# Tensor-engine order of the per-chunk attention outputs, the last attention steps and the probability transposes around the large products, with matching moves of the routing work on VectorE

A Trainium2 kernel in raw Bass, reviewed for correctness before it was run.

## The reference

~~~python
import numpy as np
import jax
import jax.numpy as jnp
def _softmax(x, axis=-1):
    return jax.nn.softmax(x, axis=axis)
def _gelu(x):
    return jax.nn.gelu(x, approximate=True)
def _silu(x):
    return jax.nn.silu(x)
def _sigmoid(x):
    return jax.nn.sigmoid(x)
def _layernorm(x, axis=-1, eps=1e-05):
    m = jnp.mean(x, axis=axis, keepdims=True)
    v = jnp.var(x, axis=axis, keepdims=True)
    return (x - m) / jnp.sqrt(v + eps)
def _scatter_add(tgt, idx, src, axis=0):
    return tgt.at[idx].add(src)
def _segment_sum(src, seg, n):
    return jax.ops.segment_sum(src, seg, n)
kernel_name = 'mk_prb_d1_jaxref_r8_e1c778'
def setup_inputs(seed: int=0):
    np.random.seed(seed)
    _w = jnp.asarray
    def _L0_attn_setup():
        import math
        import jax, jax.numpy as jnp
        import numpy as np
        B, L, HID = (2, 256, 256)
        H = 16
        D = HID // H
        EPS = 1e-06
        ROPE_BASE = 10000.0
        BETA_MIN, BETA_MAX = (0.8, 0.9995)
        def _rope_cache(seq_len, dim):
            half = dim // 2
            inv_freq = 1.0 / ROPE_BASE ** (jnp.arange(half, dtype=jnp.float32) / float(half))
            t = jnp.arange(seq_len, dtype=jnp.float32)
            freqs = t[:, None] * inv_freq[None, :]
            return (jnp.cos(freqs), jnp.sin(freqs))
        def _apply_rope(x, cos, sin):
            half = x.shape[-1] // 2
            xe, xo = (x[..., :half], x[..., half:])
            c = cos[None, None]
            s = sin[None, None]
            return jnp.concatenate([xe * c - xo * s, xe * s + xo * c], axis=-1)
        def _deltanet(x, Wq, Wk, Wv, Wg, bg, Wo, bo):
            Bb, Ll, _ = x.shape
            split = lambda t: t.reshape(Bb, Ll, H, D).transpose(0, 2, 1, 3)
            q = split(x @ Wq)
            k = split(x @ Wk)
            v = split(x @ Wv)
            cos, sin = _rope_cache(Ll, D)
            q = _apply_rope(q, cos, sin)
            k = _apply_rope(k, cos, sin)
            beta = jax.nn.sigmoid(x @ Wg + bg)
            beta = jnp.clip(beta, BETA_MIN, BETA_MAX).transpose(0, 2, 1)
            phi_q = jax.nn.elu(q) + 1.0
            phi_k = jax.nn.elu(k) + 1.0
            pq = phi_q.transpose(2, 0, 1, 3)
            pk = phi_k.transpose(2, 0, 1, 3)
            vt = v.transpose(2, 0, 1, 3)
            bt = beta.transpose(2, 0, 1)
            S0 = jnp.zeros((Bb, H, D, D), jnp.float32)
            z0 = jnp.zeros((Bb, H, D), jnp.float32)
            def step(carry, inp):
                S, z = carry
                pq_t, pk_t, v_t, b_t = inp
                S = S * b_t[..., None, None] + pk_t[..., :, None] * v_t[..., None, :]
                z = z * b_t[..., None] + pk_t
                numer = jnp.einsum('bhd,bhde->bhe', pq_t, S)
                denom = jnp.sum(pq_t * z, axis=-1, keepdims=True) + EPS
                return ((S, z), numer / denom)
            (_, _), y = jax.lax.scan(step, (S0, z0), (pq, pk, vt, bt))
            y = y.transpose(1, 0, 2, 3).reshape(Bb, Ll, HID)
            return y @ Wo + bo
        key = jax.random.key(seed)
        ks = jax.random.split(key, 6)
        sc = 1.0 / math.sqrt(HID)
        return {'x': jax.random.normal(ks[0], (B, L, HID), jnp.float32), 'Wq': jax.random.normal(ks[1], (HID, HID), jnp.float32) * sc, 'Wk': jax.random.normal(ks[2], (HID, HID), jnp.float32) * sc, 'Wv': jax.random.normal(ks[3], (HID, HID), jnp.float32) * sc, 'Wg': jax.random.normal(ks[4], (HID, H), jnp.float32) * sc, 'bg': jnp.full((H,), math.log(0.98 / (1.0 - 0.98)), jnp.float32), 'Wo': jax.random.normal(ks[5], (HID, HID), jnp.float32) * sc, 'bo': jnp.zeros((HID,), jnp.float32)}
    _L0_attn_in = _L0_attn_setup()
    def _L0_ffn_setup():
        import jax, jax.numpy as jnp
        import numpy as np
        HIDDEN = 256
        INTER = 1024
        RETRIEVAL = 128
        NUM_EXPERTS = 512
        NUM_KEYS = 64
        TOP_K = 8
        B, S = (4, 256)
        key = jax.random.key(seed)
        ks = jax.random.split(key, 8)
        sc = 0.02
        return {'hidden_states': jax.random.normal(ks[0], (B, S, HIDDEN), jnp.float32), 'W_q': jax.random.normal(ks[1], (HIDDEN, RETRIEVAL), jnp.float32) * sc, 'keys': jax.random.normal(ks[2], (2, RETRIEVAL // 2, NUM_KEYS), jnp.float32) * sc, 'down_embed': jax.random.normal(ks[3], (NUM_EXPERTS, HIDDEN), jnp.float32) * sc, 'up_embed': jax.random.normal(ks[4], (NUM_EXPERTS, HIDDEN), jnp.float32) * sc, 'gate_w': jax.random.normal(ks[5], (HIDDEN, INTER), jnp.float32) * sc, 'up_w': jax.random.normal(ks[6], (HIDDEN, INTER), jnp.float32) * sc, 'down_w': jax.random.normal(ks[7], (INTER, HIDDEN), jnp.float32) * sc}
    _L0_ffn_in = _L0_ffn_setup()
    _d = {'L0_attn_x': _L0_attn_in['x'], 'L0_attn_Wq': _L0_attn_in['Wq'], 'L0_attn_Wk': _L0_attn_in['Wk'], 'L0_attn_Wv': _L0_attn_in['Wv'], 'L0_attn_Wg': _L0_attn_in['Wg'], 'L0_attn_bg': _L0_attn_in['bg'], 'L0_attn_Wo': _L0_attn_in['Wo'], 'L0_attn_bo': _L0_attn_in['bo'], 'L0_ffn_W_q': _L0_ffn_in['W_q'], 'L0_ffn_keys': _L0_ffn_in['keys'], 'L0_ffn_down_embed': _L0_ffn_in['down_embed'], 'L0_ffn_up_embed': _L0_ffn_in['up_embed'], 'L0_ffn_gate_w': _L0_ffn_in['gate_w'], 'L0_ffn_up_w': _L0_ffn_in['up_w'], 'L0_ffn_down_w': _L0_ffn_in['down_w']}
    _x0 = _d['L0_attn_x']
    _d['L0_attn_x'] = jax.random.normal(jax.random.fold_in(jax.random.key(seed), 1), (1, 1024, 256), dtype=_x0.dtype)
    del _x0
    return _d
def reference(L0_attn_x, L0_attn_Wq, L0_attn_Wk, L0_attn_Wv, L0_attn_Wg, L0_attn_bg, L0_attn_Wo, L0_attn_bo, L0_ffn_W_q, L0_ffn_keys, L0_ffn_down_embed, L0_ffn_up_embed, L0_ffn_gate_w, L0_ffn_up_w, L0_ffn_down_w):
    def _L0_attn_ref(x, Wq, Wk, Wv, Wg, bg, Wo, bo):
        import math
        import jax, jax.numpy as jnp
        import numpy as np
        B, L, HID = (2, 256, 256)
        H = 16
        D = HID // H
        EPS = 1e-06
        ROPE_BASE = 10000.0
        BETA_MIN, BETA_MAX = (0.8, 0.9995)
        def _rope_cache(seq_len, dim):
            half = dim // 2
            inv_freq = 1.0 / ROPE_BASE ** (jnp.arange(half, dtype=jnp.float32) / float(half))
            t = jnp.arange(seq_len, dtype=jnp.float32)
            freqs = t[:, None] * inv_freq[None, :]
            return (jnp.cos(freqs), jnp.sin(freqs))
        def _apply_rope(x, cos, sin):
            half = x.shape[-1] // 2
            xe, xo = (x[..., :half], x[..., half:])
            c = cos[None, None]
            s = sin[None, None]
            return jnp.concatenate([xe * c - xo * s, xe * s + xo * c], axis=-1)
        def _deltanet(x, Wq, Wk, Wv, Wg, bg, Wo, bo):
            Bb, Ll, _ = x.shape
            split = lambda t: t.reshape(Bb, Ll, H, D).transpose(0, 2, 1, 3)
            q = split(x @ Wq)
            k = split(x @ Wk)
            v = split(x @ Wv)
            cos, sin = _rope_cache(Ll, D)
            q = _apply_rope(q, cos, sin)
            k = _apply_rope(k, cos, sin)
            beta = jax.nn.sigmoid(x @ Wg + bg)
            beta = jnp.clip(beta, BETA_MIN, BETA_MAX).transpose(0, 2, 1)
            phi_q = jax.nn.elu(q) + 1.0
            phi_k = jax.nn.elu(k) + 1.0
            pq = phi_q.transpose(2, 0, 1, 3)
            pk = phi_k.transpose(2, 0, 1, 3)
            vt = v.transpose(2, 0, 1, 3)
            bt = beta.transpose(2, 0, 1)
            S0 = jnp.zeros((Bb, H, D, D), jnp.float32)
            z0 = jnp.zeros((Bb, H, D), jnp.float32)
            def step(carry, inp):
                S, z = carry
                pq_t, pk_t, v_t, b_t = inp
                S = S * b_t[..., None, None] + pk_t[..., :, None] * v_t[..., None, :]
                z = z * b_t[..., None] + pk_t
                numer = jnp.einsum('bhd,bhde->bhe', pq_t, S)
                denom = jnp.sum(pq_t * z, axis=-1, keepdims=True) + EPS
                return ((S, z), numer / denom)
            (_, _), y = jax.lax.scan(step, (S0, z0), (pq, pk, vt, bt))
            y = y.transpose(1, 0, 2, 3).reshape(Bb, Ll, HID)
            return y @ Wo + bo
        return _deltanet(x, Wq, Wk, Wv, Wg, bg, Wo, bo)
    def _L0_ffn_ref(hidden_states, W_q, keys, down_embed, up_embed, gate_w, up_w, down_w):
        import jax, jax.numpy as jnp
        import numpy as np
        HIDDEN = 256
        INTER = 1024
        RETRIEVAL = 128
        NUM_EXPERTS = 512
        NUM_KEYS = 64
        TOP_K = 8
        B, S = (4, 256)
        b, s, h = hidden_states.shape
        n = b * s
        queries = (hidden_states @ W_q).reshape(2, n, RETRIEVAL // 2)
        routing = jnp.einsum('tnd,tdk->tnk', queries, keys)
        scores2, idx2 = jax.lax.top_k(routing, TOP_K)
        sx, sy = (scores2[0], scores2[1])
        ix, iy = (idx2[0], idx2[1])
        all_scores = (sx[:, :, None] + sy[:, None, :]).reshape(n, TOP_K * TOP_K)
        all_idx = (ix[:, :, None] * NUM_KEYS + iy[:, None, :]).reshape(n, TOP_K * TOP_K)
        scores, pk = jax.lax.top_k(all_scores, TOP_K)
        indices = jnp.take_along_axis(all_idx, pk, axis=-1)
        de = down_embed[indices]
        ue = up_embed[indices]
        x = hidden_states.reshape(n, h)
        ew = jnp.einsum('nh,nkh->nk', x, de)
        ew = jax.nn.silu(ew) * jax.nn.softmax(scores, axis=-1)
        experts_states = jnp.einsum('nk,nkh->nh', ew, ue).reshape(b, s, h)
        mlp = jax.nn.silu(x @ gate_w) * (x @ up_w) @ down_w
        return mlp.reshape(b, s, h) + experts_states
    x = L0_attn_x
    xn = _layernorm(x, axis=-1)
    x = x + _L0_attn_ref(xn, L0_attn_Wq, L0_attn_Wk, L0_attn_Wv, L0_attn_Wg, L0_attn_bg, L0_attn_Wo, L0_attn_bo) + _L0_ffn_ref(xn, L0_ffn_W_q, L0_ffn_keys, L0_ffn_down_embed, L0_ffn_up_embed, L0_ffn_gate_w, L0_ffn_up_w, L0_ffn_down_w)
    return x
_drawn_inputs = setup_inputs
def setup_inputs(seed=0):
    import zlib
    import numpy as np
    out = dict(_drawn_inputs(seed))
    spreads = {'L0_attn_bg': (3.891820192337036, 0.2), 'L0_attn_bo': (0.0, 0.1)}
    factors = {'L0_attn_Wq': 3.138,
     'L0_attn_Wg': 2.992,
     'L0_ffn_W_q': 8.0,
     'L0_ffn_keys': 8.0,
     'L0_ffn_down_embed': 8.0,
     'L0_ffn_up_embed': 8.0}
    for name, (base, spread) in spreads.items():
        noise = np.random.default_rng([zlib.crc32(name.encode()), seed]).standard_normal(out[name].shape)
        drawn = base * np.exp(spread * noise) if base else spread * noise
        out[name] = jnp.asarray(drawn.astype(out[name].dtype))
    for name, factor in factors.items():
        out[name] = (out[name] * factor).astype(out[name].dtype)
    return out
~~~

## The kernel before

This version passed the check below.

Parts that the change does not touch are left out, as marked.

~~~python
from contextlib import ExitStack
import concourse.bass as bass
from concourse import mybir
F32 = mybir.dt.float32
F32R = mybir.dt.float32r
BF16 = mybir.dt.bfloat16
U32 = mybir.dt.uint32
ALU = mybir.AluOpType
ACT = mybir.ActivationFunctionType
AX = mybir.AxisListType
P = 128
N_TOK = 1024
HID = 256
KC = HID // P
NT = N_TOK // P
NG = NT
HEADS = 16
D = HID // HEADS
E1 = D + 1
HG = 2
HPG = HEADS // HG
INTER = 1024
MC = INTER // P
NEXP = 512
EC = NEXP // P
NKEY = 64
TOPK = 8
NXI = NEXP // NKEY
EPS_DEN = 1e-6
EPS_LN = 1e-5
BETA_MIN, BETA_MAX = 0.8, 0.9995
MARK = -3.0e38
HALVES = 2
HT = N_TOK // HALVES
GPH = NG // HALVES
CPH = NT // HALVES
RANKED = 2
PIECES = 2 * MC + EC
HI, LO = 0, 1
PASSES = ((HI, HI), (HI, LO), (LO, HI))
CONST_PARTS = [("rankweight", TOPK), ("xno", NXI * TOPK), ("chunkcol", NT), ("ident", P), ("cos", NT * D), ("sin", NT * D),
# ... lines 42 to 48 left out
def build(nc, x, Wq, Wk, Wv, Wg, bg, Wo, bo, W_qr, keys, down_embed, up_embed, gate_w, up_w, down_w, consts, out):
# ... lines 50 to 55 left out
    with ExitStack() as ctx:
        def sb(name, shape, dt=F32):
            return ctx.enter_context(nc.sbuf_tensor(name, shape, dt))
        def sem(name):
            return ctx.enter_context(nc.semaphore(name))
        bank = [ctx.enter_context(nc.psum_tensor(f"bank{i}", [P, 512], F32)) for i in range(8)]
# ... lines 62 to 82 left out
        ROPES = 3
# ... lines 84 to 89 left out
        N_EARLY = KC * 2 * HID + KC * (HID + HEADS) + KC * P + 2 * 2 * NKEY
        early = sb("early", [P, N_EARLY])
        sc = early[:, 0:2048].rearrange("p (u s i n) -> p u s i n", u=2, s=2, i=4)
        WVG, WQR, KEYS, WQK = range(4)
        EARLY = ((KC, HID + HEADS), (KC, P), (2, 2 * NKEY), (KC, 2 * HID))
# ... lines 95 to 154 left out
        START = (4, 2)
# ... lines 156 to 172 left out
        S = {n: sem(n) for n in names}
# ... lines 174 to 177 left out
        PLACES = PIECES + GPH
# ... lines 179 to 256 left out
        def _(pool):
# ... lines 258 to 269 left out
            def key_scale(t):
                pool.wait_ge(S["phi_ready"], t + 1)
                pool.wait_ge(S["rdec_ready"], 1)
                kk = phi[:, t, HID:2 * HID].rearrange("p (h d) -> p h d", d=D)
                g.tensor_tensor(kk, kk, rdec[:, t].unsqueeze(2).broadcast_to([P, HEADS, D]), ALU.mult).then_inc(S["kp_ready"], 1)
            def tok_lo(c, unit):
                pool.wait_ge(S["tok_hi"], 4 * c + 2 * unit + 2)
                for which in range(2):
                    twice, hi, lo = tok_parts(c, unit, which)
                    g.tensor_tensor(lo, twice, hi.bitcast(F32), ALU.subtract).then_inc(S["tok_lo"], 1)
            def act_lo(u):
                pool.wait_ge(S["act_hi"], u + 1)
                g.tensor_tensor(act_p[:, LO, u % MC, :], sil[:, u % 2], act_p[:, HI, u % MC, :].bitcast(F32), ALU.subtract).then_inc(S["act_lo"], 1)
            def pair_sums():
                for side in range(2):
# ... lines 285 to 319 left out
            at = slice(early_at(WQR), early_at(WQK))
            g.tensor_tensor(early_p[:, LO, at], early[:, at], early_p[:, HI, at].bitcast(F32), ALU.subtract).then_inc(S["route_w_lo"], 1)
            pool.wait_ge(S["early_hi"], 1)
            at_v = slice(early_at(WVG), early_at(WVG + 1))
            g.tensor_tensor(early_p[:, LO, at_v], early[:, at_v], early_p[:, HI, at_v].bitcast(F32), ALU.subtract).then_inc(S["v_w_lo"], 1)
            split_weights(pool, g, 0)
            split_weights(pool, g, 2)
# ... lines 327 to 340 left out
            for H in range(HALVES):
                for q in range(START[0] if H == 0 else 0, PIECES):
# ... lines 343 to 358 left out
                    if (H, q) in ((0, 15), (0, 19), (1, 1), (1, 3)):
                        T = 2 * H + (q % 15 >= 3)
# ... lines 361 to 364 left out
        def _(act):
# ... lines 366 to 374 left out
            root(2)
            def early_hi(i, j, when, count, event):
                act.wait_ge(S[when], count)
                at = slice(early_at(i), early_at(j))
                a.activation(early_p[:, HI, at], early[:, at], ACT.Copy).then_inc(S[event], 1)
            def xnT_hi(g):
                act.wait_ge(S["xnT_done"], g + 1)
                a.activation(xnT[:, HI, :, group_cols(g)], bank[g % 3][:, 0:2 * P].rearrange("p (k n) -> p k n", k=KC), ACT.Copy).then_inc(S["xnT_hi"], 1)
            def qrT_hi(half):
                act.wait_ge(S["qr_done"], half + 1)
                a.activation(qrT[:, HI, half * 512:half * 512 + 512], bank[3 + half][:], ACT.Copy).then_inc(S["qrT_hi"], 1)
            def copy_route(half):
                act.wait_ge(S["route_done"], half + 1)
                a.activation(route[:, half].rearrange("p g n -> p (g n)"), bank[(5, 3)[half]][:], ACT.Copy).then_inc(S["route_ready"], 1)
            def copy_v(t):
                act.wait_ge(S["v_done"], t + 1)
                b = bank[6 + t % 2]
                a.activation(v1[:, t, :, 0:D], b[:, 0:HID].rearrange("p (h d) -> p h d", d=D), ACT.Copy).then_inc(S["v_ready"], 1)
                a.activation(beta[:, t * HEADS:(t + 1) * HEADS], b[:, HID:HID + HEADS], ACT.Copy).then_inc(S["z_ready"], 1)
            def weights_hi(w):
                _src, n, dst = staged[w]
                act.wait_ge(S[f"stage{w % 2}_in"], 16 * (w // 2 + 1))
                a.activation(dst[:, HI], stage[:, w % 2, 0:n], ACT.Copy).then_inc(S["stage_hi"], 1)
            def tok_hi(c, unit):
                act.wait_ge(S["kp_ready"], c + 1)
                if c >= 1:
                    act.wait_ge(S["t_done"], 4 * (c - 1) + 2 * unit + 2)
                for which in range(2):
                    twice, hi, _lo = tok_parts(c, unit, which)
                    a.activation(hi, twice, ACT.Copy).then_inc(S["tok_hi"], 1)
            def silu(u):
                act.wait_ge(S["gate_done"], u + 1)
                if u >= 2:
                    act.wait_ge(S["act_lo"], u - 1)
                a.activation(sil[:, u % 2], place_bank(gate_place(u))[:], ACT.Silu).then_inc(S["silu_ready"], 1)
            def copy_round(c, r):
                act.wait_ge(S["t_done"], 4 * c + r + 1)
# ... lines 412 to 416 left out
            def act_hi(u):
                act.wait_ge(S["mlp_ready"], u + 1)
                a.activation(act_p[:, HI, u % MC, :], sil[:, u % 2], ACT.Copy).then_inc(S["act_hi"], 1)
            xnT_hi(0)
            xnT_hi(1)
# ... lines 422 to 449 left out
            for k in range(KC):
                act.wait_ge(S["deT_done"], k + 1)
                a.activation(deT[:, HI, k], bank[(4, 5)[k]][:], ACT.Copy).then_inc(S["deT_hi"], 1)
            weights_hi(3)
            def features(t):
# ... lines 455 to 474 left out
            def copy_qT(c):
                act.wait_ge(S["qT_done"], c)
                a.activation(qT, bank[7][:, 0:HID].rearrange("p (k n) -> p k n", k=HG), ACT.Copy).then_inc(S["qT_ready"], 1)
            def yT_hi(c):
                act.wait_ge(S["yT_done"], c + 1)
                at = (c % CPH) * P
                a.activation(yT[:, HI, :, at:at + P], bank[7][:, 0:HID].rearrange("p (k n) -> p k n", k=HG), ACT.Copy).then_inc(S["yT_hi"], 1)
            def coef_hi(g):
                act.wait_ge(S["coefprod_ready"], g + 1)
                if g % GPH >= 2:
                    act.wait_ge(S["fin_done"], g - 1)
                a.activation(coef[:, g % 2, HI], hT[:, :, group_cols(g, HT)], ACT.Copy).then_inc(S["coef_hi"], 1)
            def attention(H, q):
                for c, step in steps(H, q):
                    if step == 0:
# ... lines 490 to 499 left out
            for H in range(HALVES):
                for q in range(START[0] if H == 0 else 0, PIECES):
                    if q < 2 * MC and q % 2 == 0:
                        silu(H * MC + q // 2)
                    elif q >= 2 * MC:
                        v = H * EC + q - 2 * MC
                        act.wait_ge(S["h_done"], v + 1)
                        if v == 0:
                            act.wait_ge(S["psel_ready"], 1)
                            act.wait_ge(S["rowsum_ready"], 1)
                        if v == 2:
                            act.wait_ge(S["yrank_steps"], 4 * (NG // RANKED))
                        a.activation(hT[:, v % EC, :], place_bank(h_place(v))[:], ACT.Silu).then_inc(S["h_ready"], 1)
                    if (H, q) != (0, START[0]):
                        attention(H, q)
                    if q < 2 * MC and q % 2 == 1:
                        act_hi(H * MC + q // 2)
                    if H == 0 and q in (4, 6, 8, 10):
                        weights_hi(2 + q // 2)
                attention(H, PIECES)
                for i in range(GPH):
                    coef_hi(H * GPH + i)
                    attention(H, PIECES + i + 1)
        @block.tensor
        def _(pe):
            t_ = nc.tensor
            def product(out_, pairs_):
                n = len(pairs_) * len(PASSES)
                i = 0
                for lhs, rhs in pairs_:
                    for a, b in PASSES:
                        mm = t_.matmul(out_, lhs(a), rhs(b), start=i == 0, stop=i == n - 1)
                        i += 1
                return mm
            def gate_or_up(u, w_p, n, event):
                m, half = u % MC, u // MC
                if u == 0:
                    pe.wait_ge(S["xnT_lo"], NG)
                    for w in ((0, 1) if w_p is gate_p else (2, 3)):
                        wait_split(pe, w)
                wait_place_free(pe, n)
                product(place_bank(n)[:], [(lambda s, k=k: w_p[:, s, k, m * P:(m + 1) * P], lambda s, k=k: xnT[:, s, k, half * HT:(half + 1) * HT])
                                           for k in range(KC)]).then_inc(S[event], 1)
            PRELUDE = {t: (u, w_p, gate_place(u) + i, ("gate_done", "up_done")[i])
                       for t, (u, i, w_p) in zip((3, 4, 5, 6), ((0, 0, gate_p), (0, 1, up_p), (1, 0, gate_p), (1, 1, up_p)))}
            pe.wait_ge(S["identr_ready"], 1)
            def transpose_xn(g):
                pe.wait_ge(S["xn_ready"], g + 1)
                if g >= 3:
                    pe.wait_ge(S["xnT_lo"], g - 2)
                for k in range(KC):
                    mm = t_.transpose(bank[g % 3][:, k * P:(k + 1) * P], xn[:, g % 2, k * P:(k + 1) * P], ident)
                mm.then_inc(S["xnT_done"], 1)
            def queries(half):
                pe.wait_ge(S["route_w_lo"], 1)
                pe.wait_ge(S["xnT_lo"], 4 * half + 4)
                product(bank[3 + half][:], [(lambda s, k=k: early_w(WQR, s)[:, k, :], lambda s, k=k: xnT[:, s, k, half * 512:half * 512 + 512])
                                            for k in range(KC)]).then_inc(S["qr_done"], 1)
            def routing(half):
                pe.wait_ge(S["qrT_lo"], half + 1)
                for i in range(4):
                    c = (4 * half + i) * P
                    mm = product(bank[(5, 3)[half]][:, i * P:(i + 1) * P], [(lambda s: qrT[:, s, c:c + P], lambda s: early_w(KEYS, s)[:, half, :])])
                mm.then_inc(S["route_done"], 1)
            def v_and_z(t):
                if t == 0:
# ... lines 566 to 570 left out
                product(bank[6 + t % 2][:, 0:HID + HEADS], [(lambda s, k=k: xnT[:, s, k, t * P:(t + 1) * P], lambda s, k=k: early_w(WVG, s)[:, k, :])
                                                            for k in range(KC)]).then_inc(S["v_done"], 1)
            for g in range(NG):
                transpose_xn(g)
# ... lines 575 to 588 left out
            for k in range(KC):
                for e in range(EC):
                    mm = t_.transpose(bank[(4, 5)[k]][:, e * P:(e + 1) * P], de_sb[:, e, k * P:(k + 1) * P], ident)
                mm.then_inc(S["deT_done"], 1)
            pe.wait_ge(S["qk_w_lo"], 1)
            pe.wait_ge(S["z_ready"], NT)
            for t in range(NT):
                if t >= 2:
                    pe.wait_ge(S["ropeAB_ready"], 2 * (t - 1))
                product(bank[6 + t % 2][:], [(lambda s, k=k: xnT[:, s, k, t * P:(t + 1) * P], lambda s, k=k: early_w(WQK, s)[:, k, :])
                                             for k in range(KC)]).then_inc(S["qk_done"], 1)
                if t == 1:
                    pe.wait_ge(S["beta_ready"], 1)
                    t_.transpose(bank[3][:, 0:P], beta, ident).then_inc(S["betaT_done"], 1)
                if t in PRELUDE:
                    if t == 3:
                        pe.wait_ge(S["betaT_ready"], 1)
                    if t == 4:
                        pe.wait_ge(S["deT_lo"], 1)
                    gate_or_up(*PRELUDE[t])
                if t == 3:
                    pe.wait_ge(S["rdecT_ready"], 1)
                    pe.wait_ge(S["deT_lo"], KC)
                    t_.transpose(bank[5][:, 0:P], decT, ident).then_inc(S["rdec_done"], 1)
                    pe.wait_ge(S["consts_in"], 48)
                    for hg in range(HG):
                        mm = t_.matmul(bank[5][:, P + hg * NT:P + (hg + 1) * NT], con("headrows")[:, hg * P:(hg + 1) * P], endcol[:], start=True, stop=True)
                    mm.then_inc(S["enddec_done"], 1)
            def down_embed_products(v):
                e, half = v % EC, v // EC
                n = h_place(v)
                wait_place_free(pe, n)
                if v == 0:
                    pe.wait_ge(S["deT_lo"], KC)
                product(place_bank(n)[:], [(lambda s, k=k: deT[:, s, k, e * P:(e + 1) * P], lambda s, k=k: xnT[:, s, k, half * HT:(half + 1) * HT])
                                           for k in range(KC)]).then_inc(S["h_done"], 1)
            def transpose_round(c, r):
                pe.wait_ge(S["tok_lo"], 4 * c + 2 * (r // 2) + 2)
                if c == 0 and r == 0:
                    pe.wait_ge(S["rdec_ready"], 1)
                    pe.wait_ge(S["enddec_ready"], 1)
                if r % 2 == 1:
                    pe.wait_ge(S["t_ready_act"], 2 * c + r // 2 + 1)
                elif c >= 1 or r >= 2:
                    pe.wait_ge(S["t_ready_dve"], 2 * c + r // 2)
                for which in range(2):
                    for i in range(2):
                        h = 4 * r + 2 * i
                        mm = t_.matmul(bank[5][:, (2 * which + i) * P:(2 * which + i + 1) * P],
                                       qk_tok[:, which, h:h + 2, :, :].rearrange("p h s d -> p (h s d)"), identr[:], start=True, stop=True)
                mm.then_inc(S["t_done"], 1)
            def scores(c, unit):
                pe.wait_ge(S["t_ready_act"], 2 * c + unit + 1)
                pe.wait_ge(S["t_ready_dve"], 2 * c + unit + 1)
                n = 2 * c + unit
                if n >= 1:
                    pe.wait_ge(S["sc_ready"], 2 * n)
                else:
                    pe.wait_ge(S["silu_ready"], 1)
                    pe.wait_ge(S["mlp_ready"], 1)
                for i in range(4):
                    for odd in range(2):
# ... lines 651 to 653 left out
                        if i == 3:
                            mm.then_inc(S["s_done"], 1)
            def chunk_update(c):
                if c == 0:
                    pe.wait_ge(S["ropeAB_ready"], 2 * NT)
                else:
                    pe.wait_ge(S["y_ready"], c)
                for hg in range(HG):
                    mm = t_.matmul(bank[6][:, hg * HPG * E1:(hg + 1) * HPG * E1], phi[:, c, HID + hg * P:HID + (hg + 1) * P],
                                   v1[:, c, hg * HPG:(hg + 1) * HPG, :].rearrange("p h e -> p (h e)"), start=True, stop=True)
                mm.then_inc(S["u_done"], 1)
            def q_transposes(c):
                pe.wait_ge(S["yT_lo"], c)
                if c >= 2:
                    pe.wait_ge(S["y_done"], c)
                for k in range(HG):
                    mm = t_.transpose(bank[7][:, k * P:(k + 1) * P], phi[:, c, k * P:(k + 1) * P], ident)
                mm.then_inc(S["qT_done"], 1)
            def y_transposes(c):
                pe.wait_ge(S["y_ready"], c + 1)
                if c >= 1:
                    pe.wait_ge(S["qT_ready"], c)
                for k in range(HG):
                    mm = t_.transpose(bank[7][:, k * P:(k + 1) * P], y[:, k * HPG:(k + 1) * HPG, :].rearrange("p h d -> p (h d)"), ident)
                mm.then_inc(S["yT_done"], 1)
            def outputs(c):
                first = True
                if c >= 1:
                    pe.wait_ge(S["y_ready"], c)
                    pe.wait_ge(S["upd_ready"], 2 * min(c + 1, NT - 1))
                    pe.wait_ge(S["state_ready"], 2 * c)
                    pe.wait_ge(S["qT_ready"], c)
                    for hg in range(HG):
                        t_.matmul(bank[6][:, hg * HPG * E1:(hg + 1) * HPG * E1], qT[:, hg, :], state[:, hg, :], start=first, stop=False, skip_group_check=True)
                        first = False
                if c < NT - 1:
                    pe.wait_ge(S["upd_ready"], 2 * c + 2)
                pe.wait_ge(S["sc_ready"], 4 * c + 4)
                for h in range(HEADS):
                    unit, i, odd = h // HPG, (h % HPG) // 2, h % 2
                    mm = t_.matmul(bank[6][:, h * E1:(h + 1) * E1], sc[:, unit, odd, i, :], v1[:, c, h, :], start=first, stop=h == HEADS - 1, skip_group_check=True)
                    first = False
                mm.then_inc(S["y_done"], 1)
            def prob_transposes(g):
                pe.wait_ge(S["prob_ready"], g + 1)
                pe.wait_ge(S["beyond2_ready"], g // GPH + 1)
                if g % GPH >= 2:
                    pe.wait_ge(S["coefprod_ready"], g - 1)
                elif g % GPH == 0:
                    pe.wait_ge(S["sc_ready"], 4 * CPH * (g // GPH + 1))
                for e in range(EC):
                    mm = t_.transpose(bank[3 + g % 2][:, e * P:(e + 1) * P], prob[:, g % GPH, 2 * e:2 * e + 2, :].rearrange("p i j -> p (i j)"), ident)
                mm.then_inc(S["pT_done"], 1)
            def attention(H, q):
                for c, step in steps(H, q):
                    if step == 4:
                        scores(c, 1)
                        if c >= 1:
                            q_transposes(c)
                    if step == 5:
                        outputs(c)
                    if step == 6:
                        y_transposes(c)
                for c, step in steps(H, q):
                    if step in (0, 1, 3):
                        transpose_round(c, step)
                    if step == 2:
                        scores(c, 0)
                        transpose_round(c, 2)
                        if c < NT - 1:
                            chunk_update(c)
            transpose_round(0, 0)
            for H in range(HALVES):
                for q in range(START[0] if H == 0 else 0, PIECES):
                    if q < 2 * MC:
                        u = H * MC + q // 2
                        if q % 2 == 0:
                            gate_or_up(u, gate_p, gate_place(u), "gate_done")
                        else:
                            gate_or_up(u, up_p, gate_place(u) + 1, "up_done")
                    else:
                        down_embed_products(H * EC + q - 2 * MC)
                    if (H, q) != (0, START[0]):
                        attention(H, q)
                attention(H, PIECES)
                for g in range(H * GPH, (H + 1) * GPH):
                    n = fin_place(g)
                    o = place_bank(n)[:, 0:HID]
                    wait_place_free(pe, n)
                    pe.wait_ge(S["act_lo"], (H + 1) * MC)
                    gc = group_cols(g, HT)
                    if g == 0:
                        for w in (-2, -1):
                            wait_split(pe, len(staged) + w)
                    for m in range(MC):
                        for a, b in PASSES:
                            t_.matmul(o, act_p[:, a, m, gc], down_p[:, b, m, :], start=(m, a, b) == (0, HI, HI), stop=False)
                    if g == H * GPH:
                        prob_transposes(g)
                    if g + 1 < (H + 1) * GPH:
                        prob_transposes(g + 1)
                    attention(H, PIECES + g % GPH + 1)
                    pe.wait_ge(S["yT_lo"], 2 * (g // 2) + 2)
                    for k in range(HG):
                        for a, b in PASSES:
                            t_.matmul(o, yT[:, a, k, gc], wo_p[:, b, k, :], start=False, stop=False)
                    pe.wait_ge(S["coef_lo"], g + 1)
                    for e in range(EC):
                        for a, b in PASSES:
                            mm = t_.matmul(o, coef[:, g % 2, a, e, :], ue_p[:, b, e, :], start=False, stop=e == EC - 1 and (a, b) == PASSES[-1])
                    mm.then_inc(S["fin_done"], 1)
        @block.vector
        def _(dve):
            v = nc.vector
            def statistics(T):
                dve.wait_ge(S[f"x{T}_in"], 16)
                for g in (2 * T, 2 * T + 1):
                    v.bn_stats(stats[:, g, :], x_sb[:, g, :]).then_inc(S["stat_ready"], 1)
                for g in (2 * T, 2 * T + 1):
                    dve.wait_ge(S["stat_ready"], g + 1)
                    v.bn_aggr(mv[:, g, :], stats[:, g, :]).then_inc(S["aggr_ready"], 1)
                dve.wait_ge(S["aggr_ready"], 2 * T + 2)
                v.tensor_scalar(std[:, 2 * T:2 * T + 2], mv[:, 2 * T:2 * T + 2, 1], EPS_LN, None, ALU.add).then_inc(S["std_in"], 1)
            def xnT_lo(g):
                dve.wait_ge(S["xnT_hi"], g + 1)
# ... lines 779 to 802 left out
            at = slice(early_at(WQK), N_EARLY)
            v.tensor_tensor(early_p[:, LO, at], early[:, at], early_p[:, HI, at].bitcast(F32), ALU.subtract).then_inc(S["qk_w_lo"], 1)
            qrT_lo(0)
            qrT_lo(1)
# ... lines 807 to 819 left out
            b3 = beta.rearrange("p (t h) -> p t h", h=HEADS)
            v.tensor_tensor(b3, b3, bg_sb[:].unsqueeze(1).broadcast_to([P, NT, HEADS]), ALU.add).then_inc(S["zb_ready"], 1)
            def rope(t):
                dve.wait_ge(S["qk_done"], t + 1)
# ... lines 824 to 828 left out
                for z, w in ((ropeA[:, t % ROPES], "cos"), (phi[:, t], "sin")):
                    v.tensor_tensor(z.rearrange("p (h d) -> p h d", d=D), b,
                                    con(w)[:, t * D:(t + 1) * D].unsqueeze(1).broadcast_to([P, 2 * HEADS, D]), ALU.mult).then_inc(S["ropeAB_ready"], 1)
            def feature(t):
                dve.wait_ge(S["feat_in"], 2 * t + 2)
                v.scalar_tensor_tensor(phi[:, t, :], ropeA[:, t % ROPES], 1.0, phi[:, t], ALU.min, ALU.add).then_inc(S["phi_ready"], 1)
            def mlp(u):
                dve.wait_ge(S["silu_ready"], u + 1)
                dve.wait_ge(S["up_done"], u + 1)
                v.tensor_tensor(sil[:, u % 2], sil[:, u % 2], place_bank(gate_place(u) + 1)[:], ALU.mult).then_inc(S["mlp_ready"], 1)
            def choose_pairs():
                dve.wait_ge(S["pair_ready"], 1)
# ... lines 841 to 848 left out
            def count_pairs():
                dve.wait_ge(S["marked_ready"], NG)
                v.tensor_scalar(chosen, chosen, MARK, None, ALU.is_equal).then_inc(S["chosen_ready"], 1)
                dve.wait_ge(S["chosen_ready"], 1)
                v.tensor_reduce(rowcount[:], chosen.rearrange("p g (a b) -> p g a b", b=TOPK), AX.X, ALU.add).then_inc(S["rowcount_ready"], 1)
# ... lines 854 to 858 left out
            for t in range(NT):
# ... lines 860 to 865 left out
                if t == 0:
                    dve.wait_ge(S["zexp_ready"], 1)
                    v.tensor_scalar(beta, beta, 1.0, None, ALU.add).then_inc(S["zden_ready"], 1)
                    dve.wait_ge(S["zden_ready"], 1)
                    v.reciprocal(beta, beta).then_inc(S["zrec_ready"], 1)
                    dve.wait_ge(S["zrec_ready"], 1)
                    v.tensor_scalar(beta, beta, BETA_MIN, BETA_MAX, ALU.max, ALU.min).then_inc(S["beta_ready"], 1)
                if t == 2:
# ... lines 874 to 877 left out
                    dve.wait_ge(S["decT_ready"], 1)
                    v.tensor_scalar(endcol[:], con("chunkcol"), decT[:, P - 1:P], None, ALU.mult).then_inc(S["endcol_ready"], 1)
                    dve.wait_ge(S["endcol_ready"], 1)
                    v.reciprocal(decT, decT).then_inc(S["rdecT_ready"], 1)
                if t == 1:
                    for k in range(KC):
                        dve.wait_ge(S["deT_hi"], k + 1)
                        v.tensor_tensor(deT[:, LO, k], bank[(4, 5)[k]][:], deT[:, HI, k].bitcast(F32), ALU.subtract).then_inc(S["deT_lo"], 1)
                if t == 2:
                    split_weights(dve, v, 3)
# ... lines 888 to 892 left out
            feature(NT - 1)
            def rank_y(n):
                gs = slice(n * RANKED, (n + 1) * RANKED)
                if n == 0:
# ... lines 897 to 911 left out
                v.tensor_tensor(yrank[:, gs, :].rearrange("p g j -> p (g j)"), ym[:, :, 0], ym[:, :, 1], ALU.add).then_inc(S["yrank_steps"], 1)
            def sums():
                dve.wait_ge(S["psel_ready"], 1)
                v.tensor_reduce(rowsum[:], pair.rearrange("p g (a b) -> p g a b", b=TOPK), AX.X, ALU.add).then_inc(S["rowsum_ready"], 1)
# ... lines 916 to 928 left out
                v.tensor_tensor(beyond1[:], beyond1[:], rtotal[:], ALU.mult).then_inc(S["beyond1_ready"], 1)
            def prob_mask(g):
                dve.wait_ge(S["xlimit_ready"], 1)
                dve.wait_ge(S["yrank_steps"], 4 * (g // RANKED + 1))
# ... lines 933 to 939 left out
            def copy_round(c, r):
# ... lines 941 to 943 left out
                v.tensor_copy(qk4[:, r], bank[5][:].rearrange("p (w i n) -> p w i n", w=2, i=2)).then_inc(S["t_ready_dve"], 1)
            def mask(c, unit):
                if unit == 0 and c >= 1:
                    dve.wait_ge(S["y_done"], c)
                for odd in range(2):
                    dve.wait_ge(S["s_done"], 4 * c + 2 * unit + odd + 1)
                    v.tensor_tensor(sc[:, unit, odd], bank[3 + odd][:].rearrange("p (i n) -> p i n", n=P),
                                    causal[:].unsqueeze(1).broadcast_to([P, 4, P]), ALU.mult).then_inc(S["sc_ready"], 1)
            def chunk_sum(c):
                dve.wait_ge(S["u_done"], c + 1)
# ... lines 954 to 956 left out
                for hg in range(HG):
                    v.scalar_tensor_tensor(upd[:, hg], bank[6][:, hg * HPG * E1:(hg + 1) * HPG * E1], enddec[:, hg, c:c + 1],
                                           headblock[:], ALU.mult, ALU.mult).then_inc(S["upd_ready"], 1)
            def advance_state(c):
                for hg in range(HG):
                    dve.wait_ge(S["upd_ready"], 2 * c + hg + 1)
                    if c == 0:
                        v.tensor_copy(state[:, hg], upd[:, hg]).then_inc(S["state_ready"], 1)
                    else:
                        v.scalar_tensor_tensor(state[:, hg], state[:, hg], enddec[:, hg, c:c + 1], upd[:, hg], ALU.mult, ALU.add).then_inc(S["state_ready"], 1)
            def normalise(c):
                yb = bank[6][:, 0:HEADS * E1].rearrange("p (h e) -> p h e", e=E1)
                dve.wait_ge(S["y_done"], c + 1)
                v.scalar_tensor_tensor(den[:], rdec[:, c, :], EPS_DEN, yb[:, :, D], ALU.mult, ALU.add).then_inc(S["den_ready"], 1)
                dve.wait_ge(S["den_ready"], c + 1)
# ... lines 972 to 975 left out
                if c >= 1:
                    dve.wait_ge(S["yT_done"], c)
                v.tensor_tensor(y, yb[:, :, 0:D], rden[:].unsqueeze(2).broadcast_to([P, HEADS, D]), ALU.mult).then_inc(S["y_ready"], 1)
            def yT_lo(c):
                dve.wait_ge(S["yT_hi"], c + 1)
# ... lines 981 to 987 left out
            def coef_product(g):
                dve.wait_ge(S["pT_done"], g + 1)
                dve.wait_ge(S["h_ready"], (g // GPH + 1) * EC)
                hg_ = hT[:, :, group_cols(g, HT)]
                v.tensor_tensor(hg_, bank[3 + g % 2][:].rearrange("p (e n) -> p e n", n=P), hg_, ALU.mult).then_inc(S["coefprod_ready"], 1)
            def coef_lo(g):
                dve.wait_ge(S["coef_hi"], g + 1)
                if g % GPH >= 2:
                    dve.wait_ge(S["fin_done"], g - 1)
                v.tensor_tensor(coef[:, g % 2, LO], hT[:, :, group_cols(g, HT)], coef[:, g % 2, HI].bitcast(F32), ALU.subtract).then_inc(S["coef_lo"], 1)
            def attention(H, q):
                for c, step in steps(H, q):
                    if step == 4:
                        mask(c, 1)
                    if step == 5:
                        normalise(c)
                        if c < NT - 1:
                            advance_state(c)
                    if step == 6:
                        yT_lo(c)
                for c, step in steps(H, q):
                    if step == 1:
                        copy_round(c, 1)
                    if step == 3:
                        copy_round(c, 3)
                    if step == 2:
                        mask(c, 0)
                        if c < NT - 1:
                            chunk_sum(c)
            for H in range(HALVES):
                for q in range(START[0] if H == 0 else 0, PIECES):
                    if q < 2 * MC and q % 2 == 1:
                        mlp(H * MC + q // 2)
                    if H == 0:
                        if q in (9, 12, 16, 17):
                            rank_y((9, 12, 16, 17).index(q))
                        if q == 13:
                            sums()
                    attention(H, q)
                    if H == 0:
                        if q == 4:
                            choose_pairs()
                        if q == 5:
                            count_pairs()
                        if q == 6:
                            match_x()
                        if q in (5, 7, 8, 11):
                            split_weights(dve, v, 4 + (5, 7, 8, 11).index(q))
                        if q in (13, 14, 15, 16):
                            prob_mask(q - 13)
                    elif q in (2, 4, 6, 8):
                        prob_mask(GPH + q // 2 - 1)
                attention(H, PIECES)
                dve.wait_ge(S["prob_ready"], (H + 1) * GPH)
                dve.wait_ge(S["beyond1_ready"], 2)
                v.tensor_tensor(prob[:, :, NXI - 1, NKEY - 1], prob[:, :, NXI - 1, NKEY - 1], beyond1[:, H * GPH:(H + 1) * GPH], ALU.add).then_inc(S["beyond2_ready"], 1)
                coef_product(H * GPH)
                for g in range(H * GPH, (H + 1) * GPH):
                    coef_lo(g)
                    if g + 1 < (H + 1) * GPH:
                        coef_product(g + 1)
                    attention(H, PIECES + g % GPH + 1)
                    finish(g)
def constants():
    import numpy as np
    cols, n = const_columns()
    c = np.zeros((P, n), np.float32)
    def put(name, a):
        lo, hi = cols[name]
        c[:, lo:hi] = np.broadcast_to(np.asarray(a, np.float32).reshape(-1 if np.ndim(a) == 1 else P, *([] if np.ndim(a) == 1 else [-1])), (P, hi - lo))
    p = np.arange(P)
# ... lines 1059 to 1073 left out
_INS = ["L0_attn_x", "L0_attn_Wq", "L0_attn_Wk", "L0_attn_Wv", "L0_attn_Wg", "L0_attn_bg", "L0_attn_Wo", "L0_attn_bo",
        "L0_ffn_W_q", "L0_ffn_keys", "L0_ffn_down_embed", "L0_ffn_up_embed", "L0_ffn_gate_w", "L0_ffn_up_w", "L0_ffn_down_w"]
def kernel(**inputs):
# ... lines 1077 to 1081 left out
    for name in _INS:
        a = np.ascontiguousarray(inputs[name])
        arrays[name] = a
        args.append(nc.dram_tensor(name, a.shape, mybir.dt.from_np(a.dtype), kind="ExternalInput").ap())
    arrays["constants"] = constants()
    args.append(nc.dram_tensor("constants", arrays["constants"].shape, F32, kind="ExternalInput").ap())
    out = nc.dram_tensor("out", (1, N_TOK, HID), F32, kind="ExternalOutput").ap()
# ... lines 1089 to 1092 left out
~~~

## The change

The small matmuls of `outputs(c)` used to run as one block after the product of their place. The change cuts `outputs(c)` into five parts and issues each part between two wide matmuls of that place's product, or of the first final product, so that small and large matmuls alternate. `attention(H, PIECES)` and `prob_transposes` move inside the final product's loop over `m`. VectorE's `rank_y`, `sums`, `prob_mask` and one `split_weights` are shifted to fill the new waits.

~~~diff
--- before.py
+++ after.py
@@ -522,25 +522,27 @@
                     attention(H, PIECES + i + 1)
         @block.tensor
         def _(pe):
             t_ = nc.tensor
-            def product(out_, pairs_):
+            def product(out_, pairs_, beside=None):
                 n = len(pairs_) * len(PASSES)
                 i = 0
                 for lhs, rhs in pairs_:
                     for a, b in PASSES:
                         mm = t_.matmul(out_, lhs(a), rhs(b), start=i == 0, stop=i == n - 1)
                         i += 1
+                        if beside is not None and i < n:
+                            beside(i - 1)
                 return mm
-            def gate_or_up(u, w_p, n, event):
+            def gate_or_up(u, w_p, n, event, beside=None):
                 m, half = u % MC, u // MC
                 if u == 0:
                     pe.wait_ge(S["xnT_lo"], NG)
                     for w in ((0, 1) if w_p is gate_p else (2, 3)):
                         wait_split(pe, w)
                 wait_place_free(pe, n)
                 product(place_bank(n)[:], [(lambda s, k=k: w_p[:, s, k, m * P:(m + 1) * P], lambda s, k=k: xnT[:, s, k, half * HT:(half + 1) * HT])
-                                           for k in range(KC)]).then_inc(S[event], 1)
+                                           for k in range(KC)], beside).then_inc(S[event], 1)
             PRELUDE = {t: (u, w_p, gate_place(u) + i, ("gate_done", "up_done")[i])
                        for t, (u, i, w_p) in zip((3, 4, 5, 6), ((0, 0, gate_p), (0, 1, up_p), (1, 0, gate_p), (1, 1, up_p)))}
             pe.wait_ge(S["identr_ready"], 1)
             def transpose_xn(g):
@@ -613,16 +615,16 @@
                     pe.wait_ge(S["consts_in"], 48)
                     for hg in range(HG):
                         mm = t_.matmul(bank[5][:, P + hg * NT:P + (hg + 1) * NT], con("headrows")[:, hg * P:(hg + 1) * P], endcol[:], start=True, stop=True)
                     mm.then_inc(S["enddec_done"], 1)
-            def down_embed_products(v):
+            def down_embed_products(v, beside=None):
                 e, half = v % EC, v // EC
                 n = h_place(v)
                 wait_place_free(pe, n)
                 if v == 0:
                     pe.wait_ge(S["deT_lo"], KC)
                 product(place_bank(n)[:], [(lambda s, k=k: deT[:, s, k, e * P:(e + 1) * P], lambda s, k=k: xnT[:, s, k, half * HT:(half + 1) * HT])
-                                           for k in range(KC)]).then_inc(S["h_done"], 1)
+                                           for k in range(KC)], beside).then_inc(S["h_done"], 1)
             def transpose_round(c, r):
                 pe.wait_ge(S["tok_lo"], 4 * c + 2 * (r // 2) + 2)
                 if c == 0 and r == 0:
                     pe.wait_ge(S["rdec_ready"], 1)
@@ -675,26 +677,32 @@
                     pe.wait_ge(S["qT_ready"], c)
                 for k in range(HG):
                     mm = t_.transpose(bank[7][:, k * P:(k + 1) * P], y[:, k * HPG:(k + 1) * HPG, :].rearrange("p h d -> p (h d)"), ident)
                 mm.then_inc(S["yT_done"], 1)
-            def outputs(c):
-                first = True
-                if c >= 1:
+            def outputs(c, part):
+                if part == 0 and c >= 1:
                     pe.wait_ge(S["y_ready"], c)
                     pe.wait_ge(S["upd_ready"], 2 * min(c + 1, NT - 1))
                     pe.wait_ge(S["state_ready"], 2 * c)
                     pe.wait_ge(S["qT_ready"], c)
                     for hg in range(HG):
-                        t_.matmul(bank[6][:, hg * HPG * E1:(hg + 1) * HPG * E1], qT[:, hg, :], state[:, hg, :], start=first, stop=False, skip_group_check=True)
-                        first = False
-                if c < NT - 1:
-                    pe.wait_ge(S["upd_ready"], 2 * c + 2)
-                pe.wait_ge(S["sc_ready"], 4 * c + 4)
-                for h in range(HEADS):
-                    unit, i, odd = h // HPG, (h % HPG) // 2, h % 2
-                    mm = t_.matmul(bank[6][:, h * E1:(h + 1) * E1], sc[:, unit, odd, i, :], v1[:, c, h, :], start=first, stop=h == HEADS - 1, skip_group_check=True)
-                    first = False
-                mm.then_inc(S["y_done"], 1)
+                        t_.matmul(bank[6][:, hg * HPG * E1:(hg + 1) * HPG * E1], qT[:, hg, :], state[:, hg, :], start=hg == 0, stop=False, skip_group_check=True)
+                if part == 1:
+                    if c == 0:
+                        pe.wait_ge(S["upd_ready"], 2)
+                    pe.wait_ge(S["sc_ready"], 4 * c + 2)
+                if part == 3:
+                    pe.wait_ge(S["sc_ready"], 4 * c + 4)
+                if part >= 1:
+                    for h in range(4 * part - 4, 4 * part):
+                        unit, i, odd = h // HPG, (h % HPG) // 2, h % 2
+                        mm = t_.matmul(bank[6][:, h * E1:(h + 1) * E1], sc[:, unit, odd, i, :], v1[:, c, h, :],
+                                       start=c == 0 and h == 0, stop=h == HEADS - 1, skip_group_check=True)
+                    if part == 4:
+                        mm.then_inc(S["y_done"], 1)
+            def outputs_at(H, q):
+                at = [c for c, step in steps(H, q) if step == 5]
+                return (lambda part: outputs(at[0], part)) if at else None
             def prob_transposes(g):
                 pe.wait_ge(S["prob_ready"], g + 1)
                 pe.wait_ge(S["beyond2_ready"], g // GPH + 1)
                 if g % GPH >= 2:
@@ -709,10 +717,8 @@
                     if step == 4:
                         scores(c, 1)
                         if c >= 1:
                             q_transposes(c)
-                    if step == 5:
-                        outputs(c)
                     if step == 6:
                         y_transposes(c)
                 for c, step in steps(H, q):
                     if step in (0, 1, 3):
@@ -724,19 +730,19 @@
                             chunk_update(c)
             transpose_round(0, 0)
             for H in range(HALVES):
                 for q in range(START[0] if H == 0 else 0, PIECES):
+                    beside = outputs_at(H, q)
                     if q < 2 * MC:
                         u = H * MC + q // 2
                         if q % 2 == 0:
-                            gate_or_up(u, gate_p, gate_place(u), "gate_done")
+                            gate_or_up(u, gate_p, gate_place(u), "gate_done", beside)
                         else:
-                            gate_or_up(u, up_p, gate_place(u) + 1, "up_done")
+                            gate_or_up(u, up_p, gate_place(u) + 1, "up_done", beside)
                     else:
-                        down_embed_products(H * EC + q - 2 * MC)
+                        down_embed_products(H * EC + q - 2 * MC, beside)
                     if (H, q) != (0, START[0]):
                         attention(H, q)
-                attention(H, PIECES)
                 for g in range(H * GPH, (H + 1) * GPH):
                     n = fin_place(g)
                     o = place_bank(n)[:, 0:HID]
                     wait_place_free(pe, n)
@@ -744,15 +750,22 @@
                     gc = group_cols(g, HT)
                     if g == 0:
                         for w in (-2, -1):
                             wait_split(pe, len(staged) + w)
+                    first = g == H * GPH
+                    beside = outputs_at(H, PIECES + 1) if first else None
                     for m in range(MC):
-                        for a, b in PASSES:
-                            t_.matmul(o, act_p[:, a, m, gc], down_p[:, b, m, :], start=(m, a, b) == (0, HI, HI), stop=False)
-                    if g == H * GPH:
-                        prob_transposes(g)
-                    if g + 1 < (H + 1) * GPH:
-                        prob_transposes(g + 1)
+                        for i, (a, b) in enumerate(PASSES):
+                            t_.matmul(o, act_p[:, a, m, gc], down_p[:, b, m, :], start=(m, i) == (0, 0), stop=False)
+                            if beside is not None and m >= MC - 5 and i == 1:
+                                beside(m - MC + 5)
+                        if first and m == 2:
+                            attention(H, PIECES)
+                        if m == (6, 3)[H]:
+                            if first:
+                                prob_transposes(g)
+                            if g + 1 < (H + 1) * GPH:
+                                prob_transposes(g + 1)
                     attention(H, PIECES + g % GPH + 1)
                     pe.wait_ge(S["yT_lo"], 2 * (g // 2) + 2)
                     for k in range(HG):
                         for a, b in PASSES:
@@ -1015,27 +1028,30 @@
                         if c < NT - 1:
                             chunk_sum(c)
             for H in range(HALVES):
                 for q in range(START[0] if H == 0 else 0, PIECES):
+                    if H == 0:
+                        if q in (9, 13):
+                            rank_y(q // 4 - 2)
+                        if q == 13:
+                            sums()
+                        if q == 17:
+                            rank_y(2)
+                            rank_y(3)
                     if q < 2 * MC and q % 2 == 1:
                         mlp(H * MC + q // 2)
-                    if H == 0:
-                        if q in (9, 12, 16, 17):
-                            rank_y((9, 12, 16, 17).index(q))
-                        if q == 13:
-                            sums()
                     attention(H, q)
                     if H == 0:
                         if q == 4:
                             choose_pairs()
                         if q == 5:
                             count_pairs()
                         if q == 6:
                             match_x()
-                        if q in (5, 7, 8, 11):
-                            split_weights(dve, v, 4 + (5, 7, 8, 11).index(q))
-                        if q in (13, 14, 15, 16):
-                            prob_mask(q - 13)
+                        if q in (5, 7, 10, 11):
+                            split_weights(dve, v, 4 + (5, 7, 10, 11).index(q))
+                        if q in (14, 15, 16, 17):
+                            prob_mask(q - 14)
                     elif q in (2, 4, 6, 8):
                         prob_mask(GPH + q // 2 - 1)
                 attention(H, PIECES)
                 dve.wait_ge(S["prob_ready"], (H + 1) * GPH)
~~~

## The check

The check is the build for the chip, then a run in the instruction-level simulator with its race detector on. The run must end, and the outputs must be finite and agree with the reference within bounds. The ways it can end:

A. it passes
B. a data race: two accesses to the same memory (SBUF, PSUM or DRAM) that nothing orders, a PSUM bank conflict among them
C. a semaphore race: a wait that different increments can meet, or an increment or clear that is not ordered with a wait and can change what the wait sees
D. deadlock or hang: instructions wait on each other for ever, whether the build finds the cycle, the simulator stops, or the run times out
E. NaN or inf turns up in an output or on the way
F. wrong values: finite, but they differ from the reference by more than the check allows
G. a read of memory that was never written or still holds another tile's data, or an access out of bounds
H. the build refuses the kernel: no space, an operand or instruction that the hardware rules do not allow, or a check of the builder such as low-precision accumulation
I. the chip stops the program with an error

## The review, before the run

`steps` is hidden. Its spacing is inferred from `START = (4, 2)`, the new q values 9, 13, 17 and `PIECES + 1`: four places per chunk. Step 5 then falls at 9, 13, 17, 21 in half 0 and at 7, 11, 15, 19 in half 1. Every one is issued by `outputs_at`, either inside a product (q < 20) or in the first final product (21). In half 1, place 21 yields `None`.

**Parts.** A product has 2 × 3 = 6 matmuls and `i < n` gives `beside(0..4)`. The final product gives m = 3..7, also parts 0..4. Heads `4 * part - 4` to `4 * part` cover 0..15 once. `mm` in `product` is still its own last matmul, so `then_inc(S[event], 1)` is right.

**Bank 6.** For c >= 1, part 0 keeps `y_ready`, `upd_ready` at 2·min(c+1, 7), `state_ready` and `qT_ready`. The first of the two `upd_ready` waits already covered the dropped 2c+2. For c = 0, part 1 waits for `upd_ready` 2, so `chunk_sum(0)` has read the bank. Exactly one start flag opens each chunk: hg 0, or head 0 when c = 0. The place products use other banks, and the final group was already left open across other matmuls. Safe.

**sc.** `mask` adds 2 per unit. Parts 1 and 2 read unit 0 after 4c+2; parts 3 and 4 read unit 1 after 4c+4. The next overwrite waits for `y_done`, raised by part 4. Safe.

**Cycle inside a place.** The product at q now cannot finish before `outputs(c)`.
- On VectorE it needs `mask(c, 1)` from place q−1, ahead of `mlp` at q.
- It also needs `chunk_sum(c)` from q−3 (for c < 7) and `normalise(c-1)` from an earlier place: q−4 within a half, place 21 of half 0 for chunk 4. None of these needs the product at q.
- On ScalarE it needs `copy_qT(c)`, whose call is hidden. At step 4, beside `q_transposes`, it is safe.
- At step 5 it would hang at q = 17: ScalarE waits for `h_done` before `attention`, while `h_done` would wait for `qT_ready`. Step 4 is the natural place.

**Final products, half 0.**
- `attention(0, 20)` now follows `act_lo` 8, the bank wait and three m trips. `act_lo(7)` hangs on `mlp(7)` at place 15, so there is no cycle.
- Part 0 at m = 3 follows `q_transposes(3)` at m = 2.
- At m = 6, `prob_transposes(0)` waits for `beyond2_ready`, which VectorE raises after `mask(3, 1)` and before `normalise(3)`.
- Both transposes are issued before part 4, so `coef_product(1)` is satisfied before VectorE waits for `y_done` 4. No cycle.

**Final products, half 1.** `y_transposes(7)` runs at m = 2, before the transposes at m = 3. VectorE's `yT_lo(7)` therefore completes before `beyond2_ready` 2 is needed.

**Banks 3 and 4.** The first transpose of each half waits for `sc_ready` 16 or 32. Later reuse waits for `coefprod_ready` g−1. Safe.

**VectorE moves.**
- `prob_mask` at 14..17 needs `yrank_steps` 4, 4, 8, 8. `rank_y(0)` at 9 and `rank_y(1)` at 13 supply them.
- ScalarE's wait for 16 at v = 2 (place 18) is met by `rank_y(3)` at 17.
- Split 6 moves from 8 to 10. Its high half comes at 8, and split 7 still follows at 11. No listed weight load waits for split 6, assuming eight staged pieces.

**Least trust.** `rank_y(2)` and `rank_y(3)` now run back to back and appear to share the scratch `ym`. The last step of one reads it and the first of the next writes it. The kernel elsewhere guards such same-engine reuse, with `endcol_ready` before `reciprocal(decT, decT)`. A missing guard in the hidden lines would be a race.

Second, `sums()` now waits for `psel_ready` before `mlp(6)`. If its producer sat behind `act_lo(6)`, the engines would hang. ScalarE's visible loop never produces it, and earlier scheduling suggests it is done well before place 13.

Numerics are unchanged: each accumulation keeps its order. Shapes, dtypes and allocations are untouched.

Chances: A 71%, B 9%, C 1%, D 14%, E 1%, F 2%, G 1%, H 1%, I 0%.

Forecast: A

## The result

The version passed the check.

## Which parts matter

Each of these was run through the same check:

- the change without its part at lines 748 to 1037 (from `for m in range(MC):`) of the kernel before: deadlocked ("DeadlockException: Deadlock detected! / simulate(): machine quiescent with 12 timeline(s) still parked — deadlock: /   core 0 I-1360: parked on SemWait { wait: SyncWait { sync_type: semaphore, id: 200, ant_name: Some("beyond2_ready"), wait_mode: sem_ge_imm, wait_value: Some(1), wait_reg: None }, receive_overhead_ns: 12 }")

## Why

Place numbers below rest on `steps`, whose body is left out. They assume chunks 0 to 3 start at places 4, 8, 12 and 16 of half 0 and chunks 4 to 7 at places 2, 6, 10 and 14 of half 1, with PIECES = 20.

**The moved `attention(H, PIECES)`.** This is what the run with a part left out decides. That variant keeps the deletion of TensorE's old call before `for g in range(H * GPH, (H + 1) * GPH):`. It drops the replacement, `if first and m == 2: attention(H, PIECES)`, and the final product's calls of `beside`, so `outputs(3)` is missing too.

In code order TensorE goes from place 19 of half 0 into the final product for g = 0, and then into `prob_transposes(0)`. That function holds the only printed wait on `beyond2_ready`, with value `g // GPH + 1` = 1, as in the message. VectorE raises that semaphore only after its own `attention(H, PIECES)`. There `mask(3, 1)` first waits for `s_done` at 4·3 + 2 + 0 + 1 = 15.

`scores(3, 1)` is then issued nowhere. `scores` raises `s_done` by 2 per unit, so the count stops at 14. VectorE never reaches `beyond2_ready`, and TensorE waits for ever. The root is a producer missing from the program.

In the full change `scores(3, 1)` comes at m = 2 and the transposes at m = 6 in half 0. In half 1, m = 2 issues `y_transposes(7)` before the transposes at m = 3, so VectorE can finish `yT_lo(7)` and reach the second `beyond2_ready`. Transposes placed before the attention call would stop on the same wait, there as a cycle, since the calls VectorE needs would stand behind it on TensorE (not run).

**Part 0 of `outputs(3)`.** It waits for `qT_ready` 3. `copy_qT(3)` needs `qT_done` 3, which `q_transposes(3)` raises at m = 2. `beside(m - MC + 5)` begins at m = 3. With the attention call after that point, TensorE would wait on its own later instruction (not run).

**Every chunk issued once.** Six matmuls per product with `i < n` give `beside(0)` to `beside(4)`. The final product gives m − 3 = 0 to 4. Four parts of four heads cover 0 to 15. A chunk left out would leave `normalise(c)` waiting for `y_done` c + 1, so the pass also shows that `outputs_at` finds all eight.

**Bank 6.** In `outputs`, each chunk has one start: `start=hg == 0` for c ≥ 1, or `start=c == 0 and h == 0`. The interleaved wide matmuls write the place's bank. A start on each part's first head would clear the bits set by the state term and lose it for c ≥ 1 (not run). At c = 0, `pe.wait_ge(S["upd_ready"], 2)` in part 1 keeps head 0 behind `chunk_sum(0)`.

**`sc`.** `sc_ready` at 4c + 2 guards parts 1 and 2, and 4c + 4 guards parts 3 and 4. `mask` overwrites only after `y_done` c, raised in part 4.

**VectorE moves.** `prob_mask` at 14 to 17 needs `yrank_steps` 4, 4, 8, 8, supplied by `rank_y(0)` at 9 and `rank_y(1)` at 13. ScalarE's wait for 16 at v = 2 is met by the two calls at 17.

**Not settled.** The left-out part joins the final loop and the VectorE moves, so neither was tested alone. That TensorE got as far as `prob_transposes` suggests that the split outputs in half 0's places also run under the old VectorE order. The message prints one of 12 parked timelines, so `mask(3, 1)` as the holder comes from the code. The guards on `ym` lie in lines left out; the pass with the race detector on is the evidence for them.

## On a chip

Nothing shown ran on a chip, so whether alternating small and wide matmuls gains any time there is open. The PSUM page of the Trainium skill says that two engines on one bank and quadrant at once raise an error on the chip, so every bank that TensorE shares with VectorE or ScalarE depends on its semaphore waits, which were checked only in the simulator.

## The review in hindsight

The forecast of A was right. The steps that decided it were in the final products: "Part 0 at m = 3 follows `q_transposes(3)` at m = 2", and the note that VectorE raises `beyond2_ready` "after `mask(3, 1)` and before `normalise(3)`". The moved code needs both orders to run to its end. The run with the part left out stops on that same `beyond2_ready` wait once the moved attention call is gone.

The review put its largest share of doubt, 14%, on D, which is how the shown variant failed. It worked out that a `copy_qT` at step 5 would hang at place 17, and called step 4 the natural place. The pass agrees that no such hang exists, though the call itself is in lines left out. Its race concern over `ym` was likewise tied to hidden lines and is answered by the pass.

One thin place: it checked the new position of `attention(H, PIECES)` for cycles, but did not state that the deletion and the insertion sit in separate hunks and must go together. The `s_done` count of 14 against 15 would have shown what that pairing carries.

## What to carry to other kernels

When a call is deleted in one place and inserted in another, treat the two as one edit, and count every semaphore that the call raises against its waits on the other engines. Here the deletion without the insertion left `s_done` one short of the next wait, and the one wait that the message printed was on a different semaphore, `beyond2_ready`. When work is threaded into a longer loop, check at each insertion point that the engine has already issued what its own wait needs through another engine.
